# A change to a kernel

A Trainium2 kernel in raw Bass. Each change is traced through the code before it is run; then its result is given, and at the end why.

## The inputs

From the reference program:

~~~python
kernel_name = 'mk_flamingo_gated_d4_seqx_r8_aca9c9'
~~~

The reference program's inputs, by name, type and shape:

~~~text
x: float32 [16, 128, 128]
ctx_768: float32 [16, 77, 96]
g_xattn: float32 [4]
g_ffn: float32 [4]
L0_xattn_wq: float32 [128, 128]
L0_xattn_bq: float32 [128]
L0_xattn_wk: float32 [96, 128]
L0_xattn_bk: float32 [128]
L0_xattn_wv: float32 [96, 128]
L0_xattn_bv: float32 [128]
L0_xattn_wo: float32 [128, 128]
L0_xattn_bo: float32 [128]
L0_ffn_uzman_embeddings: float32 [8, 128]
L0_ffn_W1: float32 [8, 128, 512]
L0_ffn_b1: float32 [8, 512]
L0_ffn_W2: float32 [8, 512, 128]
L0_ffn_b2: float32 [8, 128]
L0_ffn_onbellek_durumu: float32 [8]
L1_xattn_Wq: float32 [128, 1024]
L1_xattn_Wk: float32 [96, 1024]
L1_xattn_Wv: float32 [96, 1024]
L1_xattn_Wo: float32 [1024, 128]
L1_xattn_bo: float32 [128]
L1_ffn_gate_w: float32 [128, 8]
L1_ffn_gate_b: float32 [8]
L1_ffn_expert_w: float32 [8, 128, 128]
L1_ffn_expert_b: float32 [8, 128]
L2_xattn_Wq: float32 [128, 128]
L2_xattn_bq: float32 [128]
L2_xattn_Wk: float32 [96, 128]
L2_xattn_bk: float32 [128]
L2_xattn_Wv: float32 [96, 128]
L2_xattn_bv: float32 [128]
L2_ffn_rms_w: float32 [128]
L2_ffn_gate_w: float32 [8, 128]
L2_ffn_W1: float32 [8, 128, 512]
L2_ffn_b1: float32 [8, 512]
L2_ffn_W2: float32 [8, 512, 128]
L2_ffn_b2: float32 [8, 128]
L3_xattn_Wq: float32 [128, 128]
L3_xattn_bq: float32 [128]
L3_xattn_Wk: float32 [96, 128]
L3_xattn_bk: float32 [128]
L3_xattn_Wv: float32 [96, 128]
L3_xattn_bv: float32 [128]
L3_xattn_Wo: float32 [128, 128]
L3_xattn_bo: float32 [128]
L3_ffn_W_fc: float32 [512, 128]
L3_ffn_ln_w: float32 [512]
L3_ffn_ln_b: float32 [512]
L3_ffn_W_proj: float32 [128, 512]
~~~

## The kernel

This version passes the check below. Parts that the changes do not touch are left out, as marked.

~~~python
from contextlib import ExitStack
import concourse.bass as bass
import numpy as np
from concourse import mybir
F32 = mybir.dt.float32
F32R = mybir.dt.float32r
ALU = mybir.AluOpType
ACT = mybir.ActivationFunctionType
AX = mybir.AxisListType
P = 128
B = 16
D = 128
SK = 77
SP = 78
DC = 96
GB = 4
NG = B // GB
GT = GB * P
# ... lines 19 to 24 left out
E = 8
HID = 512
NC_HID = HID // P
WCH = 2048
# ... lines 29 to 33 left out
C_NB = C_NA + 33
C_UP = C_NB + 33
# ... lines 36 to 65 left out
def build(nc, a, out):
    ctx = ExitStack()
    with ctx:
        def sem(name):
            return ctx.enter_context(nc.semaphore(name))
        def sems(prefix, *names):
            return type(prefix, (), {n: sem(f"{prefix}_{n}") for n in names})
        ps = ctx.enter_context(nc.psum_tensor("banks", [P, 8, 512], F32))
        top = [(nc.sbuf_base + 63) // 64 * 64]
        def place(name, shape, dt=F32, at=None):
            size = int(np.prod(shape[1:])) * 4
            offset = top[0] if at is None else at[0]
            t = nc.alloc_sbuf_tensor_at(name, shape, dt, offset=offset)
            size = (size + 63) // 64 * 64
            if at is None:
                top[0] += size
            else:
                at[0] += size
                at[1] = max(at[1], at[0])
            return t
# ... lines 86 to 88 left out
        xhi = place("xhi", [P, GT], F32R)
        xlo = place("xlo", [P, GT], F32R)
# ... lines 91 to 101 left out
        ones2 = place("ones2", [64, GT], F32R)
# ... lines 103 to 116 left out
        rraw = place("rraw", [P, 16])
# ... lines 118 to 120 left out
        rowb = place("rowb", [P, E])
        b2rep = place("b2rep", [GB * E, D])
        b2m_at = [top[0], top[0]]
        b2m = place("b2m", [GB * E, GB, D])
        b1 = place("b1", [P, E * NC_HID])
        rmsw = place("rmsw", [P, 1])
        cw = place("cw", [P, GB, E])
        cT = place("cT", [GB * E, P])
        cwT = [nc.alloc_sbuf_tensor_at("cwT_hi", [E, GT], F32R, offset=b2m_at[0]), place("cwT_lo", [E, GT], F32R)]
        sel = place("sel", [E, E], F32R)
# ... lines 131 to 137 stand in the diff
        lregion = [top[0], lend]
        v8 = place("v8", [P, GB * H * P + P], F32, lregion)
        top[0] = lregion[1]
        wregion = [top[0], top[0]]
        wb = [place("wb_hi", [P, 8, WCH // 2], F32R, wregion), place("wb_lo", [P, 8, WCH // 2], F32R, wregion)]
        wend = wregion[1]
        wregion = [top[0], wend]
        wo1 = place("wo1", [P, C1, D], F32, wregion)
        q1 = place("q1", [P, C1, GT], F32, wregion)
# ... lines 147 to 149 left out
        wregion = [top[0], wend]
# ... lines 151 to 157 left out
        top[0] = wend
        rden = place("rden", [P, H])
        s0 = top[0]
# ... lines 161 to 176 left out
        q2 = [place("q2_hi", [P, GT], F32R, s), place("q2_lo", [P, GT], F32R, s)]
# ... lines 178 to 183 left out
        acc = place("acc", [P, GT], F32, s)
        yw = [place("yw0", [P, GT], F32, s), place("yw1", [P, GT], F32, s)]
# ... lines 186 to 190 left out
        hgT = place("hgT", [P, 2, 4, P], F32, s)
        assert s[1] <= nc.sbuf_usable_end, (s[1], nc.sbuf_usable_end)
        print("SBUF used", s[1], "of", nc.sbuf_usable_end)
        ld = sems("loaded", "const", "x", "xrest", "ctx", "gate", "a", "r", "raw0", "raw1", "l1raw", "l1", "b", "l3")
        su = sems("setup", "braw", "zero", "dve", "tanh", "pe", "scratch", "plink", "vlink")
# ... lines 196 to 202 stand in the diff
        h1 = sems("head128", "w", "ctx", "qmm", "qhi", "q", "kmm", "khi", "k", "vmm", "v", "s", "max", "t", "nT",
                  "st", "exp", "o", "x", "big", "link")
        mx = sems("mixed", "w", "r", "d", "e", "c", "ct_mm", "ct", "b_mm", "xb", "o", "half", "x", "link")
        tn = sems("ternary", "sum", "gamma", "w", "wT_mm", "wT", "h", "act", "var", "rstd", "norm", "t_mm", "t",
                  "y", "x", "link")
        wr = sems("split", "big", "l1")
# ... lines 209 to 212 left out
        def f32(ap):
            return ap.bitcast(F32)
# ... lines 215 to 222 left out
        class Link:
            def __init__(self, eng, s_, per, step=0):
                self.eng, self.sem, self.per, self.step, self.n = eng, s_, per, step, 0
            def mark(self, ins):
                self.n += 1
                ins.then_inc(self.sem, 1)
            def wait(self, back=0):
                assert self.n > back
                self.eng.wait_ge(self.sem, self.step * self.per + self.n - back)
            def link(self, ins):
                self.mark(ins)
                self.wait()
            def end(self):
                assert self.n == self.per, (self.n, self.per)
        N_A = 9
        @block.sync
        def _(sp):
# ... lines 240 to 251 left out
            def load_experts(layer, i):
# ... lines 253 to 256 left out
                sp.dma_start(raw[i % 2][:, :].rearrange("p (e h) -> p e h", e=n), src)\
                  .then_inc((ld.raw0, ld.raw1)[i % 2], 16)
# ... lines 259 to 265 left out
            sp.dma_start(tg[:, 0, :], row(a["g_xattn"]).to_broadcast([P, 4])).then_inc(ld.gate, 16)
            sp.dma_start(tg[:, 1, :], row(a["g_ffn"]).to_broadcast([P, 4])).then_inc(ld.gate, 16)
            sp.dma_start(emb[:, 0, :], a["L0_ffn_uzman_embeddings"]).then_inc(ld.r, 16)
            sp.dma_start(rowb[:, :], row(a["L0_ffn_onbellek_durumu"]).to_broadcast([P, E])).then_inc(ld.r, 16)
# ... lines 270 to 284 left out
            sp.dma_start(raw[0][:, :], a["L1_xattn_Wq"]).then_inc(ld.l1raw, 16)
            for i, n in enumerate(("L1_xattn_Wk", "L1_xattn_Wv")):
                sp.wait_ge(wr.l1, i + 1)
                sp.dma_start(raw[0][0:DC, :], a[n]).then_inc(ld.l1raw, 16)
# ... lines 289 to 294 left out
            sp.dma_start(rraw[:, 0:E], a["L1_ffn_gate_w"]).then_inc(ld.r, 16)
            sp.dma_start(rowb[:, :], row(a["L1_ffn_gate_b"]).to_broadcast([P, E])).then_inc(ld.r, 16)
# ... lines 297 to 330 left out
        def _(pool):
            def rsqrt_front(n):
                pool.wait_ge(fr.var, n + 1)
                pool.tensor_tensor(rstd[:, :], vv[:, :], const[:, C_HALF:C_HALF + GB], ALU.pow).then_inc(fr.rstd, 1)
            def split_chunk(src, rows, hi, lo, links, done_, count):
                pool.tensor_copy(hi, src).then_inc(su.plink, 1)
                pool.wait_ge(su.plink, links)
                pool.tensor_tensor(lo, src, f32(hi), ALU.subtract).then_inc(done_, 1)
            def keys(G, b):
                if b == 0:
                    pool.wait_ge(h8.lo, 8 * G + 8)
# ... lines 342 to 346 left out
            def normalise(hs, G, b):
                for half in range(2):
                    pool.wait_ge(hs.rden, 2 * (4 * G + b) + half + 1)
                    e_ = sh[b % 2][:, 2 * half:2 * half + 2, :, :].rearrange("p u h t -> p (u h) t")
                    r_ = rd[b % 2][:, 8 * half:8 * half + 8].unsqueeze(2).to_broadcast([P, 8, SK])
# ... lines 352 to 370 left out
            for g in range(NG):
                rsqrt_front(g + 1)
                keys(g, 0)
                for b in range(GB):
# ... lines 375 to 377 left out
                    if b < 2:
                        i = 2 * g + b
                        pool.wait_ge((ld.raw0, ld.raw1)[b], 16 * (g + 1))
                        split_chunk(raw[b][:, :], P, wb[0][:, i, :], wb[1][:, i, :], i + 1, wr.big, i + 1)
            pool.wait_ge(ff.w_ss, 1)
            pool.tensor_tensor(emb_s[:, 1:2], emb_s[:, 0:1], const[0:E, C_PLUS:C_PLUS + 1], ALU.pow).then_inc(ff.w_rt, 1)
            def lengths(n):
                pool.wait_ge(ff.nn, n + 1)
                pool.tensor_tensor(rs[:, 1, :], rs[:, 0, :], const[:, C_PLUS:C_PLUS + GB], ALU.pow).then_inc(ff.rn, 1)
            def gather(G, experts_):
                for e in experts_:
                    pool.wait_ge(ff.yw, 8 * G + e + 1)
                    if e > 1:
                        pool.wait_ge(ff.acc, 7 * G + e - 1)
                    pool.tensor_tensor(acc[:, :], acc[:, :], yw[e % 2][:, :], ALU.add).then_inc(ff.acc, 1)
            lengths(0)
            for g in range(NG):
                rows = DC if g in (1, 2) else P
                pool.wait_ge(ld.l1raw, 16 * (g + 1))
                split_chunk(raw[0][0:rows, :], rows, l1w[0][0:rows, g, :], l1w[1][0:rows, g, :], 8 + g + 1, wr.l1, g + 1)
                gather(g, (1, 2))
                rsqrt_front(NG + g + 1)
                gather(g, (3,))
                lengths(g + 1)
                gather(g, (4, 5, 6, 7))
            wait_done(pool, "ff", 1)
            prob_scratch()
            pool.memset(v1[:, :, :, :], 0.0).then_inc(su.scratch, 1)
            with pool.Fori(0, NG) as g:
                rsqrt_front(g + 2 * NG + 1)
                for b in range(GB):
                    normalise(h64, g, b)
            with pool.Fori(0, NG) as g:
                rsqrt_front(g + 3 * NG + 1)
            wait_done(pool, "mx", 1)
            pool.memset(v2[:, :, D:D + 1], 1.0).then_inc(su.scratch, 1)
            values_scratch()
            with pool.Fori(0, NG) as g:
                rsqrt_front(g + 4 * NG + 1)
            with pool.Fori(0, NG) as g:
                gather(g + NG, (1, 2))
                rsqrt_front(g + 5 * NG + 1)
                gather(g + NG, (3, 4, 5, 6, 7))
            wait_done(pool, "ff", 2)
            prob_scratch()
            with pool.Fori(0, NG) as g:
                rsqrt_front(g + 6 * NG + 1)
                keys(g + NG, 0)
                for b in range(GB):
                    if b < GB - 1:
                        keys(g + NG, b + 1)
# ... lines 429 to 434 left out
        def _(act):
            def copy(o_, i_, **kw):
                return act.activation(o_, i_, ACT.Copy, **kw)
            def front(n):
                act.wait_ge(fr.xt, n + 1)
                copy(xhi[:, :], ps[:, 7, :]).then_inc(fr.hi, 1)
            def attend(hs, G, scale, outputs):
# ... lines 442 to 446 left out
                for i in range(GB + 2):
# ... lines 448 to 451 left out
                    if 1 <= i <= GB:
                        for u in range(4):
                            act.wait_ge(hs.t, 4 * (4 * G + i - 1) + u + 1)
                            copy(prob[0:SK, u, :], ps[0:SK, 2 + u, :]).then_inc(hs.pT, 1)
                    if i < GB:
                        exps(i, (2, 3))
            def heads8(run, phase):
                def prepare(g):
                    G = g + NG * run
                    for u in range(8):
                        act.wait_ge(h8.mm, 8 * G + u + 1)
                        bank = ps[:, u % 6, :]
                        if u < 4:
                            copy(q[:, u, :, :].rearrange("p b t -> p (b t)"), bank,
                                 scale=const[:, C_CQ:C_CQ + 1]).then_inc(h8.hi, 1)
                        else:
                            copy(k[:, u - 4, :, :].rearrange("p b t -> p (b t)"), bank[:, 0:GB * SP],
                                 scale=const[:, C_CK:C_CK + 1]).then_inc(h8.hi, 1)
                    front(g + NG * phase + 1)
                    act.wait_ge(h8.v_mm, G + 1)
                    for b in range(GB):
                        blocks = v8[:, b * H * P:b * H * P + H * (P + D8)].rearrange("p (h w) -> p h w", w=P + D8)
                        ins = copy(blocks[0:SK, :, 0:D8],
                                   ps[0:SK, 6, b * P:b * P + P].rearrange("p (h d) -> p h d", h=H))
                    ins.then_inc(h8.v, 1)
                def outputs(G, b):
                    act.wait_ge(h8.o, 4 * G + b + 1)
                    copy(oT8[:, :], ps[:, 6, 0:P]).then_inc(h8.oT, 1)
                prepare(0)
                with act.Fori(0, NG - 1) as g:
                    attend(h8, g + NG * run, D8 ** -0.5, outputs)
                    prepare(g + 1)
                attend(h8, NG - 1 + NG * run, D8 ** -0.5, outputs)
            def experts(run, phase, func):
                def tanh(n):
# ... lines 487 to 492 stand in the diff
                        act.wait_ge(ff.o, 8 * G + e + 1)
                        if e >= 3:
                            act.wait_ge(ff.acc, 7 * G + e - 2)
                        act.activation(yw[e % 2][:, :] if e else acc[:, :], ps[:, 4 + e % 2, :], ACT.Identity,
                                       bias=b2T[:, e:e + 1]).then_inc(ff.y, 1)
                    for u in range(E * NC_HID):
# ... lines 499 to 515 stand in the diff
                        act.wait_ge(h64.qmm, 8 * g + c + 1)
                        copy(q1[:, c, :], ps[:, c % 4, :]).then_inc(h64.q, 1)
                    for i in range(2 * GB):
                        act.wait_ge(h64.vmm, 8 * g + i + 1)
                        copy(v1[0:SK, i // 2, 8 * (i % 2):8 * (i % 2) + 8, :].rearrange("p h d -> p (h d)"),
                             ps[0:SK, i % 4, :]).then_inc(h64.v, 1)
                    front(g + 2 * NG + 1)
                def outputs(g, b):
                    for half in range(2):
                        act.wait_ge(h64.o, 2 * (4 * g + b) + half + 1)
                        copy(oT[:, 4 * half:4 * half + 4, :].rearrange("p c t -> p (c t)"), ps[:, 6 + half, :])\
# ... lines 527 to 532 left out
            def mixed():
                with act.Fori(0, NG) as g:
                    act.wait_ge(mx.d, g + 1)
                    act.activation(rt[:, 3, :, :], rt[:, 2, :, :], ACT.Exp).then_inc(mx.e, 1)
                    front(g + 3 * NG + 1)
            def head128():
                with act.Fori(0, NG) as g:
                    act.wait_ge(h1.qmm, g + 1)
                    copy(q2[0][:, :], ps[:, 0, :]).then_inc(h1.qhi, 1)
                    act.wait_ge(h1.kmm, g + 1)
                    copy(k2[0][:, :, :].rearrange("p b t -> p (b t)"), ps[:, 1, 0:GB * SP]).then_inc(h1.khi, 1)
                    act.wait_ge(h1.vmm, g + 1)
                    copy(v2[:, :, 0:D], ps[0:SK, 2, :].rearrange("p (b d) -> p b d", b=GB)).then_inc(h1.v, 1)
                    front(g + 4 * NG + 1)
                    act.wait_ge(h1.st, g + 1)
                    act.activation(prob[0:SK, 0, :], ps[0:SK, 5, :], ACT.Exp).then_inc(h1.exp, 1)
            def ternary():
                with act.Fori(0, NG) as g:
# ... lines 551 to 553 left out
                    front(g + 7 * NG + 1)
# ... lines 555 to 560 left out
            act.wait_ge(ld.gate, 32)
            act.activation(tg[:, :, :], tg[:, :, :], ACT.Tanh).then_inc(su.tanh, 1)
# ... lines 563 to 583 left out
        def _(pe):
# ... lines 585 to 589 left out
            def front(n):
                pe.wait_ge(fr.xn, n + 1)
                for t in range(GB):
                    ins = pe.transpose(ps[:, 7, t * P:t * P + P], xn[:, t, :], idn)
                ins.then_inc(fr.xt, 1)
# ... lines 595 to 626 left out
            def heads8(run, phase):
# ... lines 628 to 630 left out
                def blocks(g):
                    G = g + NG * run
                    pe.wait_ge(fr.lo, g + NG * phase + 1)
                    pe.wait_ge(h8.ctx, G + 1)
                    for u in range(8):
                        if u >= 6:
                            pe.wait_ge(h8.lo, 8 * G + u - 5)
                        cols = slice(4 * (u % 4), 4 * (u % 4) + 4)
                        if u < 4:
                            o_ = ps[:, u % 6, :]
# ... lines 641 to 656 left out
                def scores(G, b, u):
                    if b == 0 and u == 0:
                        pe.wait_ge(h8.lo, 8 * G + 8)
# ... lines 660 to 684 left out
            def experts(run, phase):
# ... lines 686 to 688 left out
                else:
                    pe.wait_ge(ff.w_ss, 2)
                for j in range(1 if run else 2):
                    ins = pe.transpose(ps[:, 6, 8 * j:8 * j + E], emb[:, 2 * j, :], const[0:E, C_ID:C_ID + E])
                ins.then_inc(ff.w_mm, 1)
# ... lines 694 to 696 left out
                else:
                    pe.wait_ge(wr.big, 8)
                def logits(n_):
                    pe.wait_ge(fr.lo, n_ + 1)
                    n = E if run else 2 * E
# ... lines 702 to 707 stand in the diff
                    R = g + (NG + 1) * run
                    def up(e):
                        for c in range(NC_HID):
                            u = e * NC_HID + c
                            if u >= 4:
                                pe.wait_ge(ff.act, 32 * G + u - 3)
                            split3(ps[:, u % 4, :],
# ... lines 715 to 724 stand in the diff
                        o_ = ps[:, 4 + e % 2, :]
                        for c in range(NC_HID):
                            w_ = [z[:, 4 + e // 2, (4 * (e % 2) + c) * P:(4 * (e % 2) + c) * P + P] for z in wb]
                            pe.matmul(o_, w_[0], hhi[e % 2][:, c, :], start=(c == 0), stop=False)
                            pe.matmul(o_, w_[1], hhi[e % 2][:, c, :], start=False, stop=False)
# ... lines 730 to 749 stand in the diff
                        ins = pe.transpose(ps[:, 7, t * P:t * P + P], acc[:, t * P:t * P + P], idn)
                    ins.then_inc(ff.sum, 1)
            def heads64():
                wait_done(pe, "ff", 1)
                pe.wait_ge(ld.l1, 32)
                pe.wait_ge(wr.l1, 4)
                pe.wait_ge(su.scratch, 4)
                def blocks(g):
                    pe.wait_ge(fr.lo, g + 2 * NG + 1)
                    pe.wait_ge(h64.ctx, g + 1)
                    ct = tuple(c_[0:DC, :, :].rearrange("p b t -> p (b t)") for c_ in (chi, clo))
                    for c in range(C1):
# ... lines 762 to 766 left out
                        split3(ps[:, 4 + c % 2, 0:GB * SP], tuple(w_[0:DC, 1, c * P:c * P + P] for w_ in l1w), ct)\
# ... lines 768 to 775 left out
                def scores(g, b, u):
                    if b == 0 and u == 0:
                        pe.wait_ge(h64.k, 8 * g + 8)
                        pe.wait_ge(h64.v, 8 * g + 8)
                        pe.wait_ge(fr.lo, g + 2 * NG + 2)
# ... lines 781 to 808 left out
            def mixed():
                wait_done(pe, "h64", 1)
                pe.wait_ge(mx.w, 1)
                with pe.Fori(0, NG) as g:
                    pe.wait_ge(fr.lo, g + 3 * NG + 1)
# ... lines 814 to 823 left out
                    pe.transpose(ps[0:GB * E, 6, 0:P], cw[:, :, :].rearrange("p t e -> p (t e)"), idn)\
                        .then_inc(mx.ct_mm, 1)
                    half_(0)
                    pe.wait_ge(mx.ct, g + 1)
# ... lines 828 to 831 left out
            def head128():
# ... lines 833 to 835 left out
                with pe.Fori(0, NG) as g:
                    pe.wait_ge(fr.lo, g + 4 * NG + 1)
# ... lines 838 to 857 left out
                    for b in range(GB):
                        o_ = ps[0:SK, 5, b * P:b * P + P]
# ... lines 860 to 870 left out
            def ternary():
# ... lines 872 to 881 left out
                with pe.Fori(0, NG) as g:
                    pe.wait_ge(fr.lo, g + 7 * NG + 1)
                    for t in range(GB):
                        w_ = wf[:, :, :].rearrange("p c h -> p (c h)")
                        pe.matmul(ps[:, t, :], xhi[:, t * P:t * P + P], w_, start=True, stop=False)
                        pe.matmul(ps[:, t, :], xlo[:, t * P:t * P + P], w_, start=False, stop=True).then_inc(tn.h, 1)
# ... lines 888 to 916 left out
        def _(dve):
            def over(ap, n=E):
                return ap.unsqueeze(2).to_broadcast([P, GB, n])
            def along(col, n=E):
                return const[:, col:col + n].unsqueeze(1).to_broadcast([P, GB, n])
# ... lines 922 to 935 left out
            def front_a(gn, n):
                lk = Link(dve, fr.link, 11, n)
                for t in range(GB):
                    lk.mark(dve.bn_stats(st[:, t, :], x[:, bass.ds(gn * GB + t, 1), :].rearrange("p o d -> p (o d)")))
                variance(lk, st, D, mv[:, :, 0], mv[:, :, 1])
                dve.tensor_scalar(vv[:, :], mv[:, :, 1], const[:, bass.ds(n + C_NA, 1)], const[:, bass.ds(n + C_NB, 1)],
                                  ALU.mult, ALU.add).then_inc(fr.var, 1)
                lk.end()
            def front_b(gn, n):
                dve.wait_ge(fr.rstd, n + 1)
# ... lines 946 to 948 left out
                ins.then_inc(fr.xn, 1)
            def front_c(n):
                dve.wait_ge(fr.hi, n + 1)
                dve.tensor_tensor(xlo[:, :], ps[:, 7, :], f32(xhi[:, :]), ALU.subtract).then_inc(fr.lo, 1)
            def stage(lk, g, rows, s_):
# ... lines 954 to 956 left out
                dve.tensor_tensor(clo[0:rows, :, :], c_, f32(chi[0:rows, :, :]), ALU.subtract).then_inc(s_, 1)
            sl = Link(dve, su.vlink, 0)
            def add_to_x(tile_, w, in_, scalar, s_):
                xt = x[:, bass.ds(tile_, w), :].rearrange("p o d -> p (o d)")
                dve.scalar_tensor_tensor(out=xt, in0=in_, scalar=scalar, in1=xt, op0=ALU.mult, op1=ALU.add).then_inc(s_, 1)
            def attend(hs, G, add, prepare=None):
                for i in range(GB + 2):
                    if i < GB:
                        n = 4 * (4 * G + i)
                        for pair in range(2):
# ... lines 967 to 971 left out
                            for u in (2 * pair, 2 * pair + 1):
                                s_ = ps[:, u % 2, 0:4 * SP].rearrange("p (h t) -> p h t", h=4)[:, :, 0:SK]
                                dve.wait_ge(hs.max, n + u + 1)
                                dve.tensor_tensor(sh[i % 2][:, u, :, :], s_,
                                                  top_s[:, 4 * u:4 * u + 4].unsqueeze(2).to_broadcast([P, 4, SK]),
                                                  ALU.subtract).then_inc(hs.sub, 1)
# ... lines 978 to 991 left out
            def heads8_weights(run):
# ... lines 993 to 1004 left out
                dve.tensor_tensor(wq[1][:, :, 0:3, :], rep(a_raw[:, 0, :], P), f32(wq[0][:, :, 0:3, :]), ALU.subtract)
                dve.tensor_tensor(wk[1][0:K1, :, 0:3, :], rep(a_raw[:, 1, :], K1), f32(wk[0][0:K1, :, 0:3, :]),
                                  ALU.subtract)
                dve.tensor_tensor(wv[1][0:K1, :], a_raw[0:K1, 2, :], f32(wv[0][0:K1, :]), ALU.subtract)
                dve.tensor_tensor(bq2[32:64, :, 0:3, :], rep(a_bq[:, :], 64)[32:64], f32(bq2[32:64, :, 0:3, :]),
                                  ALU.subtract).then_inc(h8.w, 1)
            def heads8(run, phase):
                layer = 3 * run
                heads8_weights(run)
                def blocks(g):
                    G = g + NG * run
                    n = g + NG * phase + 1
                    gn = next_group(g)
                    lk = Link(dve, h8.link, 1, G)
                    stage(lk, g, DC + 1, h8.ctx)
                    lk.end()
                    front_a(gn, n)
                    for u in range(8):
                        dve.wait_ge(h8.hi, 8 * G + u + 1)
                        t_, m, w = (q, C_MQ, GT) if u < 4 else (k, C_MK, GB * SP)
                        t_ = t_[:, u % 4, :, :].rearrange("p b t -> p (b t)")
                        dve.scalar_tensor_tensor(out=t_, in0=ps[:, u % 6, 0:w], scalar=const[:, m:m + 1], in1=f32(t_),
                                                 op0=ALU.mult, op1=ALU.add).then_inc(h8.lo, 1)
                        if u == 3:
                            front_b(gn, n)
                def add(G, b):
# ... lines 1031 to 1033 left out
                front_c(NG * phase + 1)
                with dve.Fori(0, NG - 1) as g:
                    attend(h8, g + NG * run, add, lambda: blocks(g + 1))
                    front_c(g + NG * phase + 2)
                attend(h8, NG - 1 + NG * run, add)
            def second_biases(s_):
                dve.tensor_tensor(b2m[:, :, :], b2rep[:, :].unsqueeze(1).to_broadcast([GB * E, GB, D]),
                                  const[0:GB * E, C_TM:C_TM + GB].unsqueeze(2).to_broadcast([GB * E, GB, D]),
                                  ALU.mult).then_inc(s_, 1)
            def split_small(hi, lo, src):
                sl.link(dve.tensor_copy(hi, src))
                return dve.tensor_tensor(lo, src, f32(hi), ALU.subtract)
            def first_best(lk, s_, best, hit, tie, one):
                lk.link(dve.tensor_reduce(best, s_, AX.X, ALU.max))
                lk.link(dve.tensor_tensor(hit, s_, over(best), ALU.is_equal))
# ... lines 1049 to 1077 stand in the diff
                dve.wait_ge(ff.tanh, n + 1)
                lk.mark(dve.tensor_scalar(S[2], S[9], 0.5, 0.5, ALU.mult, ALU.add))
                lk.link(dve.tensor_scalar(S[3], S[9], -0.5, 0.5, ALU.mult, ALU.add))
                lk.mark(dve.tensor_tensor(R[7], R[9], over(S[3]), ALU.mult))
# ... lines 1082 to 1096 stand in the diff
                dve.wait_ge(ff.tanh, n + 1)
                lk.mark(dve.tensor_scalar(R[6], R[3], 1.0, None, ALU.add))
                lk.link(dve.tensor_scalar(R[7], R[3], -1.0, 1.0, ALU.mult, ALU.add))
                lk.link(dve.reciprocal(R[8], R[7]))
                lk.link(dve.tensor_tensor(R[9], R[6], R[8], ALU.mult))
                lk.link(dve.tensor_reduce(S[2], R[9], AX.X, ALU.add))
                lk.link(dve.reciprocal(S[3], S[2]))
                lk.link(dve.tensor_tensor(R[10], R[5], over(S[3]), ALU.mult))
                dve.tensor_scalar(cw[:, :, :], R[10], gate, None, ALU.mult).then_inc(ff.c, 1)
            def experts(run, phase):
                layer = 2 * run
                gate = tg[:, 1, layer:layer + 1]
                dve.wait_ge(ld.r, 16 * (13 if run else 4))
                n_ = E if run else 2 * E
                if not run:
                    sl.link(dve.tensor_tensor(emb[:, 1, :], emb[:, 0, :], emb[:, 0, :], ALU.mult))
                    dve.tensor_reduce(emb_s[:, 0:1], emb[:, 1, :], AX.X, ALU.add).then_inc(ff.w_ss, 1)
                    dve.wait_ge(ff.w_rt, 1)
                    sl.link(dve.tensor_scalar(emb_s[:, 2:3], emb_s[:, 1:2], 1e-8, None, ALU.add))
                    sl.link(dve.reciprocal(emb_s[:, 3:4], emb_s[:, 2:3]))
                    dve.tensor_scalar(emb[:, 2, :], emb[:, 0, :], emb_s[:, 3:4], None, ALU.mult).then_inc(ff.w_ss, 1)
                    sl.link(dve.tensor_scalar(rowb[:, :], rowb[:, :], 0.1, None, ALU.mult))
                dve.wait_ge(ff.w_mm, run + 1)
                if run:
                    sl.link(dve.tensor_scalar(rraw[:, 0:n_], ps[:, 6, 0:n_], rmsw[:, 0:1], None, ALU.mult))
                else:
                    sl.link(dve.tensor_copy(rraw[:, 0:n_], ps[:, 6, 0:n_]))
                split_small(rwt[0][:, 0:n_], rwt[1][:, 0:n_], rraw[:, 0:n_])
                sl.wait()
                dve.tensor_copy(sel[:, :], const[0:E, C_ID:C_ID + E])\
                   .then_inc(ff.w, 1)
                def squares(n):
                    if not run:
                        dve.tensor_tensor(rs[:, 2, :], mv[:, :, 1], rstd[:, :], ALU.mult).then_inc(ff.sq, 1)
# ... lines 1131 to 1145 stand in the diff
                    n = g + NG * phase + 1
                    gn = next_group(g)
                    R = g + (NG + 1) * run
                    def split(e):
                        if e >= 2:
                            dve.wait_ge(ff.o, 8 * G + e - 1)
                        for c in range(NC_HID):
                            u = NC_HID * e + c
                            dve.wait_ge(ff.act, 32 * G + u + 1)
                            dve.tensor_tensor(hlo[e % 2][:, c, :], hf[:, u % 4, :], f32(hhi[e % 2][:, c, :]),
                                              ALU.subtract).then_inc(ff.split, 1)
# ... lines 1157 to 1189 stand in the diff
                xt = x[:, bass.ds(g * GB, GB), :].rearrange("p t d -> p (t d)")
                dve.tensor_tensor(xt, xt, ps[:, 6, :], ALU.add).then_inc(s_, 1)
            def heads64():
                def blocks(g):
                    n = g + 2 * NG + 1
                    gn = next_group(g)
                    lk = Link(dve, h64.link, 1, g)
                    stage(lk, g, DC, h64.ctx)
                    lk.end()
                    front_a(gn, n)
                    for c in range(C1):
# ... lines 1201 to 1203 left out
                        if c == 1:
                            front_b(gn, n)
                def add(g, b):
# ... lines 1207 to 1209 left out
                front_c(2 * NG + 1)
                with dve.Fori(0, NG - 1) as g:
                    attend(h64, g, add, lambda: blocks(g + 1))
                    front_c(g + 2 * NG + 2)
                attend(h64, NG - 1, add)
            def mixed():
                dve.wait_ge(ld.r, 16 * 10)
                split_small(rwt[0][:, 0:E], rwt[1][:, 0:E], rraw[:, 0:E])
                second_biases(mx.w)
                R = [rt[:, i, :, :] for i in range(12)]
                S = [rs[:, i, :] for i in range(12)]
                with dve.Fori(0, NG) as g:
                    n = g + 3 * NG + 1
                    gn = next_group(g)
                    lk = Link(dve, mx.link, 36, g)
                    front_a(gn, n)
                    dve.wait_ge(mx.r, g + 1)
                    o_ = ps[:, 6, 0:GB * 16].rearrange("p (t e) -> p t e", e=16)[:, :, 0:E]
                    lk.link(dve.tensor_tensor(R[0], o_, rowb[:, :].unsqueeze(1).to_broadcast([P, GB, E]), ALU.add))
                    lk.link(dve.tensor_reduce(S[0], R[0], AX.X, ALU.max))
                    dve.tensor_tensor(R[2], R[0], over(S[0]), ALU.subtract).then_inc(mx.d, 1)
                    front_b(gn, n)
                    dve.wait_ge(mx.e, g + 1)
                    lk.link(dve.tensor_reduce(S[1], R[3], AX.X, ALU.add))
# ... lines 1234 to 1243 left out
                    dve.wait_ge(mx.ct_mm, g + 1)
                    dve.tensor_copy(cT[:, :], ps[0:GB * E, 6, 0:P]).then_inc(mx.ct, 1)
                    add_rows(g, mx.b_mm, g, mx.xb)
                    for i in range(2):
                        for e in range(4):
                            for t in range(GB):
# ... lines 1250 to 1257 left out
                                xt = x[:, bass.ds(g * GB + t, 1), :].rearrange("p o d -> p (o d)")
                                ins = dve.scalar_tensor_tensor(out=xt, in0=ps[:, t, e * P:e * P + P],
# ... lines 1260 to 1267 left out
            def head128():
# ... lines 1269 to 1277 left out
                dve.tensor_tensor(b_bq2[32:64, :], b_bq[32:64, :], f32(b_bq2[32:64, :]), ALU.subtract).then_inc(h1.w, 1)
                sl.wait()
                with dve.Fori(0, NG) as g:
                    n = g + 4 * NG + 1
                    gn = next_group(g)
# ... lines 1283 to 1286 left out
                    dve.tensor_tensor(q2[1][:, :], ps[:, 0, :], f32(q2[0][:, :]), ALU.subtract).then_inc(h1.q, 1)
                    dve.wait_ge(h1.khi, g + 1)
                    dve.tensor_tensor(k2[1][:, :, :].rearrange("p b t -> p (b t)"), ps[:, 1, 0:GB * SP],
                                      f32(k2[0][:, :, :]).rearrange("p b t -> p (b t)"), ALU.subtract).then_inc(h1.k, 1)
                    front_b(gn, n)
                    dve.wait_ge(h1.s, g + 1)
                    dve.tensor_reduce(nm2[:, :].unsqueeze(2),
                                      ps[:, 3, 0:GB * SP].rearrange("p (b t) -> p b t", b=GB)[:, :, 0:SK],
                                      AX.X, ALU.max, negate=True).then_inc(h1.max, 1)
# ... lines 1296 to 1298 left out
                    for b in range(2):
                        i = g * 2 + b
                        hi, lo = (t_[:, bass.ds(i, 1), :].rearrange("p o n -> p (o n)") for t_ in wb)
                        dve.wait_ge((ld.raw0, ld.raw1)[b], 16 * (g + NG + 1))
                        lk.link(dve.tensor_scalar(raw[b][:, :], raw[b][:, :], scal[:, bass.ds(i, 1)], None, ALU.mult))
                        lk.link(dve.tensor_scalar(hi, raw[b][:, :], 1.0, None, ALU.mult))
                        dve.tensor_tensor(lo, raw[b][:, :], f32(hi), ALU.subtract).then_inc(h1.big, 1)
# ... lines 1306 to 1311 left out
                    for b in range(GB):
                        xt = x[:, bass.ds(g * GB + b, 1), :].rearrange("p o d -> p (o d)")
                        o_ = ps[:, (6, 0)[b // 2], (b % 2) * (D + 1):(b % 2) * (D + 1) + D]
                        ins = dve.scalar_tensor_tensor(out=xt, in0=o_, scalar=rden[:, 4 + b:5 + b], in1=xt,
# ... lines 1316 to 1318 left out
            def ternary():
# ... lines 1320 to 1328 left out
                for j, w_ in enumerate((wfr, wpr)):
                    wv_ = w_[:, :, :].rearrange("p c d -> p (c d)")
                    sl.link(dve.tensor_scalar(hg[:, j, :], wv_, ta[:, 14 + j:15 + j], None, ALU.is_lt))
                    ins = dve.scalar_tensor_tensor(out=wv_, in0=wv_, scalar=ta[:, 12 + j:13 + j], in1=hg[:, j, :],
# ... lines 1333 to 1338 left out
                with dve.Fori(0, NG) as g:
                    n = g + 7 * NG + 1
                    gn = next_group(g)
# ... lines 1342 to 1348 left out
                    dve.tensor_scalar(ta[:, 0:4], mh[:, 1, :], 1e-5, None, ALU.add).then_inc(tn.var, 1)
                    dve.wait_ge(tn.rstd, g + 1)
                    for t in range(GB):
                        dve.tensor_scalar(hg[:, t, :], hg[:, t, :], mh[:, 0, t:t + 1], ta[:, 4 + t:5 + t],
                                          ALU.subtract, ALU.mult).then_inc(tn.norm, 1)
# ... lines 1354 to 1363 left out
            for i in range(4):
                o_ = ps[0:DC, i, 0:GB * SP].rearrange("p (b t) -> p b t", b=GB)[:, :, 0:SK]
                dve.tensor_copy(ctxT[0:DC, GB * i:GB * i + GB, 0:SK], o_).then_inc(su.dve, 1)
# ... lines 1367 to 1369 left out
            dve.wait_ge(su.tanh, 1)
# ... lines 1371 to 1401 left out
~~~

## The check

Each version is built for the chip and then run in the instruction-level simulator with its race detector on. The run must end, and the outputs must be finite and agree with the reference within bounds. A version can fail by a data race, a semaphore race, a deadlock, NaN or inf, wrong values, a read of memory that it has not written, or a refusal by the build. The simulator fills memory that was never written with NaN and refuses most reads of bytes that still belong to an earlier tile. The race detector takes semaphore waits and drains, with what follows from them, as order. Queue order serves between TensorE's matmuls and transposes, except in the row-tile case below; on another engine it does not order a compute instruction's write after an earlier compute instruction's read, whatever the distance. It also counts as data races, when nothing orders them, two engines on one PSUM bank and 32-partition quadrant, reads included; two matmuls from different row tiles of one tiling mode into one bank and quadrant; and two Pool instructions in which different Q7 cores both read or both write the same 16 partitions, the cores being counted from each operand's start partition. A wait on an engine's compute instruction covers its earlier compute instructions. Most reads of SBUF or PSUM bytes last written under another tensor's name are refused, padding included.

## Change 1, to the kernel above

~~~diff
--- before.py
+++ after.py
@@ -131,7 +131,9 @@
         b2T = place("b2T", [P, E])
         rt = place("rt", [P, 12, GB, E])
         rs = place("rs", [P, 12, GB])
-        raw = [place("raw0", [P, WCH // 2]), place("raw1", [P, WCH // 2])]
+        raw = [place("raw0", [P, WCH // 2])]
+        xf = nc.alloc_sbuf_tensor_at("xf", [P, GT], F32, offset=top[0])
+        raw.append(place("raw1", [P, WCH // 2]))
         lregion = [top[0], top[0]]
         l1w = [place("l1w_hi", [P, 4, INNER], F32R, lregion), place("l1w_lo", [P, 4, INNER], F32R, lregion)]
         lend = lregion[1]
@@ -196,7 +198,7 @@
         fr = sems("front", "link", "var", "rstd", "xn", "xt", "hi", "lo")
         h8 = sems("heads8", "w", "ctx", "mm", "hi", "lo", "v_mm", "v", "kbd", "s", "max", "sub", "exp", "den", "rden",
                   "prob", "t", "pT", "o", "oT", "y", "x", "link")
-        ff = sems("experts", "w_mm", "w_ss", "w_rt", "w", "r", "read", "read_hi", "sq", "nn", "rn", "d", "tanh", "c", "ct_mm", "ct",
+        ff = sems("experts", "w_mm", "w_ss", "w_rt", "w", "r", "read", "read_hi", "xf", "sq", "nn", "rn", "d", "tanh", "c", "ct_mm", "ct",
                   "h", "act", "split", "o", "y", "yw", "acc", "sum", "x", "link", "link1", "link2", "link3")
         h64 = sems("heads64", "ctx", "qmm", "kmm", "vmm", "q", "k", "v", "s", "max", "sub", "exp", "den", "rden",
                    "prob", "t", "pT", "o", "oT", "y", "x", "link")
@@ -487,6 +489,7 @@
                     act.wait_ge(ff.d, n + 1)
                     t_ = (rt[:, 3, :, :], rt[:, 2, :, :]) if run else (rs[:, 9, :], rs[:, 8, :])
                     act.activation(t_[0], t_[1], ACT.Tanh, scale=0.5).then_inc(ff.tanh, 1)
+                tanh(run * (NG + 1))
                 with act.Fori(0, NG) as g:
                     G = g + NG * run
                     def output(e):
@@ -499,17 +502,20 @@
                         e, c = u // NC_HID, u % NC_HID
                         if e >= 2 and c == 0:
                             output(e - 2)
-                        if e == 1 and c == 0:
-                            tanh(g + run * (NG + 1))
+                        if e == 6 and c == 0:
+                            act.wait_ge(fr.xt, g + NG * phase + 2)
+                            copy(xf[:, :], ps[:, 7, :]).then_inc(ff.xf, 1)
                         act.wait_ge(ff.h, 32 * G + u + 1)
                         act.activation(hhi[e % 2][:, c, :], ps[:, u % 4, :], func, bias=b1[:, u:u + 1])
                         if u >= 4:
                             act.wait_ge(ff.split, 32 * G + u - 3)
                         act.activation(hf[:, u % 4, :], ps[:, u % 4, :], func, bias=b1[:, u:u + 1])\
                            .then_inc(ff.act, 1)
-                    front(g + NG * phase + 1)
+                    act.wait_ge(ff.xf, G + 1)
+                    copy(xhi[:, :], xf[:, :]).then_inc(fr.hi, 1)
                     output(E - 2)
                     output(E - 1)
+                    tanh(g + run * (NG + 1) + 1)
             def heads64():
                 def prepare(g):
                     for c in range(C1):
@@ -702,6 +708,13 @@
                     for t in range(GB):
                         ins = split3(ps[:, 7, t * 16:t * 16 + n], tokens(xT, t), tuple(w_[:, 0:n] for w_ in rwt))
                     ins.then_inc(ff.r, 1)
+                def logits_ahead(G):
+                    pe.wait_ge(ff.xf, G + 1)
+                    n = E if run else 2 * E
+                    for t in range(GB):
+                        ins = pe.matmul(ps[:, 7, t * 16:t * 16 + n], xf[:, t * P:t * P + P], rraw[:, 0:n],
+                                        start=True, stop=True)
+                    ins.then_inc(ff.r, 1)
                 logits(NG * phase)
                 with pe.Fori(0, NG) as g:
                     G = g + NG * run
@@ -715,10 +728,12 @@
                                    tuple(w_[:, e // 2, (u % 8) * P:(u % 8) * P + P] for w_ in wb), xT)\
                                 .then_inc(ff.h, 1)
                     def down(e):
-                        if e:
+                        if e == E - 1:
+                            pe.wait_ge(ff.split, 32 * G + 4 * e + 4)
+                        elif e:
                             pe.wait_ge(ff.yw, 8 * G + e)
                         for j in range(2):
-                            pe.matmul(ps[:, 6, :], sel[:, e:e + 1].to_broadcast([E, P]), cwT[j][:, :], start=(j == 0), stop=(j == 1))
+                            pe.matmul(ps[:, 0 if e == E - 1 else 6, :], sel[:, e:e + 1].to_broadcast([E, P]), cwT[j][:, :], start=(j == 0), stop=(j == 1))
                         pe.wait_ge(ff.split, 32 * G + 4 * e + 4)
                         if e >= 2:
                             pe.wait_ge(ff.y, 8 * G + e - 1)
@@ -730,20 +745,21 @@
                             ins = pe.matmul(o_, w_[0], hlo[e % 2][:, c, :], start=False, stop=(c == NC_HID - 1))
                         ins.then_inc(ff.o, 1)
                     up(0)
-                    up(1)
-                    pe.wait_ge(ff.c, G + 1)
+                    pe.wait_ge(ff.c, R + 1)
                     for t in range(GB):
                         ins = pe.transpose(ps[0:E, 6, t * P:t * P + P], cw[:, t, :], idn)
                     ins.then_inc(ff.ct_mm, 1)
+                    up(1)
                     up(2)
                     pe.wait_ge(ff.ct, G + 1)
                     for e in range(E):
                         down(e)
                         if 1 <= e < E - 2:
                             up(e + 2)
-                        if e == E - 3:
+                        if e == 3:
                             front(g + NG * phase + 1)
-                    logits(g + NG * phase + 1)
+                        if e == 4:
+                            logits_ahead(G)
                     pe.wait_ge(ff.acc, 7 * G + 7)
                     pe.wait_ge(ff.read, R + 2)
                     for t in range(GB):
@@ -1049,29 +1065,34 @@
                 lk.link(dve.tensor_tensor(hit, hit, along(C_DOWN), ALU.mult))
                 lk.link(dve.tensor_reduce(tie, hit, AX.X, ALU.max))
                 lk.link(dve.tensor_tensor(one, hit, over(tie), ALU.is_equal))
-            def route_top2(lk, n):
+            def route_top2(lk, n, part):
                 R = [rt[:, i, :, :] for i in range(12)]
                 S = [rs[:, i, :] for i in range(12)]
-                dve.wait_ge(ff.r, n + 1)
-                o_ = ps[:, 7, 0:GB * 16].rearrange("p (t e) -> p t e", e=16)
-                dve.tensor_copy(R[2], o_[:, :, 0:E])
-                dve.tensor_copy(R[1], o_[:, :, E:2 * E]).then_inc(ff.read, 1)
-                dve.wait_ge(ff.rn, n + 1)
-                lk.link(dve.tensor_scalar(S[4], S[1], 1e-8, None, ALU.add))
-                lk.link(dve.reciprocal(S[5], S[4]))
-                dve.wait_ge(ff.read, n + 1)
-                lk.link(dve.tensor_tensor(R[0], R[1], over(S[5]), ALU.mult))
-                lk.mark(dve.tensor_tensor(R[1], R[0], rowb[:, :].unsqueeze(1).to_broadcast([P, GB, E]), ALU.add))
-                lk.link(dve.tensor_reduce(S[6], R[2], AX.X, ALU.min))
-                lk.link(dve.tensor_tensor(R[3], R[2], over(S[6]), ALU.is_equal))
-                lk.link(dve.tensor_tensor(R[4], R[3], along(C_UP), ALU.mult))
-                lk.link(dve.tensor_reduce(S[7], R[4], AX.X, ALU.max))
-                lk.link(dve.tensor_tensor(R[5], R[4], over(S[7]), ALU.is_equal))
-                lk.link(dve.scalar_tensor_tensor(out=R[6], in0=R[5], scalar=-1e30, in1=R[1], op0=ALU.mult, op1=ALU.add))
-                first_best(lk, R[6], S[10], R[7], S[11], R[9])
-                lk.link(dve.scalar_tensor_tensor(out=R[10], in0=R[9], scalar=-3e30, in1=R[6], op0=ALU.mult, op1=ALU.add))
-                first_best(lk, R[10], S[6], R[3], S[7], R[11])
-                dve.tensor_tensor(S[8], S[6], S[10], ALU.subtract).then_inc(ff.d, 1)
+                if part == 0:
+                    dve.wait_ge(ff.r, n + 1)
+                    o_ = ps[:, 7, 0:GB * 16].rearrange("p (t e) -> p t e", e=16)
+                    dve.tensor_copy(R[2], o_[:, :, 0:E])
+                    dve.tensor_copy(R[1], o_[:, :, E:2 * E]).then_inc(ff.read, 1)
+                    dve.wait_ge(ff.rn, n + 1)
+                    lk.link(dve.tensor_scalar(S[4], S[1], 1e-8, None, ALU.add))
+                    lk.link(dve.reciprocal(S[5], S[4]))
+                    dve.wait_ge(ff.read, n + 1)
+                    lk.link(dve.tensor_tensor(R[0], R[1], over(S[5]), ALU.mult))
+                    lk.mark(dve.tensor_tensor(R[1], R[0], rowb[:, :].unsqueeze(1).to_broadcast([P, GB, E]), ALU.add))
+                    lk.link(dve.tensor_reduce(S[6], R[2], AX.X, ALU.min))
+                    lk.link(dve.tensor_tensor(R[3], R[2], over(S[6]), ALU.is_equal))
+                    lk.link(dve.tensor_tensor(R[4], R[3], along(C_UP), ALU.mult))
+                    lk.link(dve.tensor_reduce(S[7], R[4], AX.X, ALU.max))
+                elif part == 1:
+                    lk.link(dve.tensor_tensor(R[5], R[4], over(S[7]), ALU.is_equal))
+                    lk.link(dve.scalar_tensor_tensor(out=R[6], in0=R[5], scalar=-1e30, in1=R[1], op0=ALU.mult,
+                                                     op1=ALU.add))
+                    first_best(lk, R[6], S[10], R[7], S[11], R[9])
+                else:
+                    lk.link(dve.scalar_tensor_tensor(out=R[10], in0=R[9], scalar=-3e30, in1=R[6], op0=ALU.mult,
+                                                     op1=ALU.add))
+                    first_best(lk, R[10], S[6], R[3], S[7], R[11])
+                    dve.tensor_tensor(S[8], S[6], S[10], ALU.subtract).then_inc(ff.d, 1)
             def weigh_top2(lk, n, gate):
                 R = [rt[:, i, :, :] for i in range(12)]
                 S = [rs[:, i, :] for i in range(12)]
@@ -1082,15 +1103,18 @@
                 lk.link(dve.tensor_tensor(R[8], R[11], over(S[2]), ALU.mult))
                 lk.link(dve.tensor_tensor(R[0], R[7], R[8], ALU.add))
                 dve.tensor_scalar(cw[:, :, :], R[0], gate, None, ALU.mult).then_inc(ff.c, 1)
-            def route_top1(lk, n):
+            def route_top1(lk, n, part):
                 R = [rt[:, i, :, :] for i in range(12)]
                 S = [rs[:, i, :] for i in range(12)]
-                dve.wait_ge(ff.r, n + 1)
-                o_ = ps[:, 7, 0:GB * 16].rearrange("p (t e) -> p t e", e=16)
-                dve.tensor_copy(R[0], o_[:, :, 0:E]).then_inc(ff.read, 1)
-                dve.wait_ge(ff.read, n + 1)
-                first_best(lk, R[0], S[0], R[1], S[1], R[5])
-                dve.tensor_tensor(R[2], R[0], over(S[0]), ALU.subtract).then_inc(ff.d, 1)
+                if part == 0:
+                    dve.wait_ge(ff.r, n + 1)
+                    o_ = ps[:, 7, 0:GB * 16].rearrange("p (t e) -> p t e", e=16)
+                    dve.tensor_copy(R[0], o_[:, :, 0:E]).then_inc(ff.read, 1)
+                elif part == 1:
+                    dve.wait_ge(ff.read, n + 1)
+                    first_best(lk, R[0], S[0], R[1], S[1], R[5])
+                else:
+                    dve.tensor_tensor(R[2], R[0], over(S[0]), ALU.subtract).then_inc(ff.d, 1)
             def weigh_top1(lk, n, gate):
                 R = [rt[:, i, :, :] for i in range(12)]
                 S = [rs[:, i, :] for i in range(12)]
@@ -1131,15 +1155,20 @@
                         dve.wait_ge(ff.sq, n + 1)
                         dve.scalar_tensor_tensor(out=rs[:, 0, :], in0=rs[:, 2, :], scalar=float(D), in1=rstd[:, :],
                                                  op0=ALU.mult, op1=ALU.mult).then_inc(ff.nn, 1)
-                def route(lk, n):
-                    (route_top1 if run else route_top2)(lk, n)
+                def route(lk, n, part):
+                    (route_top1 if run else route_top2)(lk, n, part)
                 weigh = weigh_top1 if run else weigh_top2
                 s_link = (ff.link, ff.link1)[run]
                 s_link2 = (ff.link2, ff.link3)[run]
                 PER, PER2 = ((21, 5), (5, 7))[run]
                 squares(0)
+                R0 = run * (NG + 1)
                 lk = Link(dve, s_link, PER, 0)
-                route(lk, run * (NG + 1))
+                for part in range(3):
+                    route(lk, R0, part)
+                lk.end()
+                lk = Link(dve, s_link2, PER2, 0)
+                weigh(lk, R0, gate)
                 lk.end()
                 with dve.Fori(0, NG) as g:
                     G = g + NG * run
@@ -1157,33 +1186,36 @@
                     def weighted(e):
                         dve.wait_ge(ff.y, 8 * G + e + 1)
                         y_ = yw[e % 2] if e else acc
-                        dve.tensor_tensor(y_[:, :], y_[:, :], ps[:, 6, :], ALU.mult).then_inc(ff.yw, 1)
+                        dve.tensor_tensor(y_[:, :], y_[:, :], ps[:, 0 if e == E - 1 else 6, :], ALU.mult).then_inc(ff.yw, 1)
                     split(0)
-                    lk = Link(dve, s_link2, PER2, g)
-                    weigh(lk, G, gate)
-                    lk.end()
                     dve.wait_ge(ff.ct_mm, G + 1)
                     dve.tensor_copy(cwT[0][:, :], ps[0:E, 6, :]).then_inc(ff.read_hi, 1)
-                    split(1)
                     dve.wait_ge(ff.read_hi, G + 1)
                     dve.tensor_tensor(cwT[1][:, :], ps[0:E, 6, :], f32(cwT[0][:, :]), ALU.subtract).then_inc(ff.ct, 1)
+                    split(1)
                     weighted(0)
+                    lk = Link(dve, s_link, PER, g + 1)
                     for e in range(2, E):
                         split(e)
+                        if e == 2:
+                            front_a(gn, n)
                         if e == 3:
-                            front_a(gn, n)
-                        if e == 5:
                             front_b(gn, n)
                             squares(g + 1)
                         if e == E - 1:
-                            front_c(n)
+                            dve.wait_ge(fr.hi, n + 1)
+                            dve.tensor_tensor(xlo[:, :], xf[:, :], f32(xhi[:, :]), ALU.subtract).then_inc(fr.lo, 1)
                         weighted(e - 1)
+                        if e >= E - 2:
+                            route(lk, R + 1, e - E + 2)
                     weighted(E - 1)
-                    lk = Link(dve, s_link, PER, g + 1)
-                    route(lk, R + 1)
+                    route(lk, R + 1, 2)
+                    lk.end()
                     dve.wait_ge(ff.sum, G + 1)
                     xt = x[:, bass.ds(g * GB, GB), :].rearrange("p t d -> p (t d)")
                     dve.tensor_tensor(xt, xt, ps[:, 7, :], ALU.add).then_inc(ff.x, 1)
+                    lk = Link(dve, s_link2, PER2, g + 1)
+                    weigh(lk, R + 1, gate)
                     lk.end()
             def add_rows(g, s_mm, G, s_):
                 dve.wait_ge(s_mm, G + 1)
~~~

### Trace

1. The hunks, in order.
 - Allocation: `raw1` keeps its place, and `xf` [P, GT] F32 (2048 bytes) is laid over its first half.
 - Semaphores: `ff` gains `xf`.
 - ACT `experts`: the tanh moves to a prologue and to the end of each trip. At e == 6 bank 7 is copied to `xf`, and `xhi` is then made from `xf`.
 - PE: `logits_ahead` does plain F32 matmuls of `xf` and `rraw` into bank 7. `down(7)` broadcasts into bank 0. The `cw` transposes move before `up(1)` and wait `ff.c` at R + 1. `front` moves from e == 5 to e == 3, and the logits run at e == 4.
 - DVE routing: `route_top2` and `route_top1` are cut into three parts.
 - DVE loop: `weigh` moves to the prologue and the tail. `front_a` moves from e == 3 to e == 2, and `front_b` with `squares` from e == 5 to e == 3. `front_c` becomes an inline read of `xf`. Routing parts 0 and 1 run at e == 6 and 7, and part 2 after `weighted(7)`.
 - The Pool block has no hunk.

2. Allocation. `xf` is given `offset=top[0]` just before `place("raw1", ...)`, so total space does not grow. `raw1` was last read by Pool's `split_chunk` before `wr.big` reached 8, and PE waits `wr.big` 8 in run 0. Does a DMA refill `raw1` for the second expert layer while `xf` is live? The SP lines that would place it are left out, so this stays undecided. Each read of `xf` follows a write under the name `xf`.

3. Link counts. Splitting `route_top2` removes no `link` or `mark`. Part 0 has eight (two, then two, then four). Part 1 has two plus the `first_best` calls, and part 2 has one plus `first_best`. With the five visible calls in `first_best`, part 0 is `S[4]`, `S[5]`, `R[0]`, `R[1]`, `S[6]`, `R[3]`, `R[4]`, `S[7]` = 8, part 1 is 2 + 5 = 7, and part 2 is 1 + 5 = 6. The sum is 21 = PER, so `lk.end()` holds. For run 1 the one `first_best` gives 5. The builder's assertions pass.

4. The prologue, run 0. PE's `logits(NG * phase)` raises `ff.r`. DVE runs parts 0 to 2 and raises `ff.d` to 1. ACT's new `tanh(0)` waits `ff.d` 1 and raises `ff.tanh`. `weigh(lk, R0, gate)` waits `ff.tanh` 1 and raises `ff.c` to 1. PE waits `ff.c` at R + 1 = 1 with g = 0. This handover closes, since ACT has nothing ahead of that tanh that needs the loop.

5. The start of trip g = 0. PE does `up(0)`, transposes `cw` into bank 6, then `up(1)` and `up(2)`. DVE does `split(0)`, reads bank 6 into `cwT[0]` and `cwT[1]`, raises `ff.ct`, then does `split(1)` and `weighted(0)`. The early banks 0 to 3 are released by ACT's `ff.act`. ACT performs `output(0)` before hidden block 2, and PE's `down(0)` needs `ff.ct` 1 and `ff.split` 4, both already due. `ff.yw` therefore reaches 1.

6. DVE at e = 2. `split(2)` waits `ff.o` 1 and the hidden values of expert 2. `front_a(gn, n)` raises `fr.var`, and `weighted(1)` raises `ff.yw` to 2. `front_a` waits on no other engine in its printed lines, so DVE reaches e = 3.

7. DVE at e = 3. The order in the new code is `split(3)`, then `front_b(gn, n)` and `squares(g + 1)`, then `weighted(e - 1)`, which is `weighted(2)`. `front_b` opens with `dve.wait_ge(fr.rstd, n + 1)`. So the third `ff.yw` of this trip comes only after `fr.rstd` has reached n + 1. Who raises `fr.rstd` for this n, and what does that engine wait for first?

8. The raise is Pool's. `rsqrt_front(n)` waits `fr.var` n + 1 and then increments `fr.rstd` once. In Pool's printed loop for run 0 the order is `split_chunk`, `gather(g, (1, 2))`, `rsqrt_front(NG + g + 1)`, `gather(g, (3,))`, `lengths(g + 1)`. `gather` for e = 2 does `pool.wait_ge(ff.yw, 8 * G + e + 1)`, which at G = 0 is `ff.yw` >= 3.

9. With numbers for g = 0, taking the expert phase as 1 to agree with Pool's `NG + g + 1`: n = 5. DVE waits `fr.rstd` >= 6. Pool's earlier calls cover n = 0 to 4, so the count stands at 5; the call for n = 0 is in left-out lines, but the one-increment-per-n scheme fixes the total. The sixth increment is `rsqrt_front(5)`, queued behind the wait `ff.yw` >= 3. `ff.yw` stands at 2 and is raised only by `weighted`, whose next call sits behind DVE's wait.

10. Could something break the ring? The Trainium skill (PSUM) states that VectorE and GpSimdE queues are strict FIFO, so neither wait is passed by. No hunk moves `rsqrt_front` ahead of `gather(g, (1, 2))`. In the old order `front_b` stood at e == 5, after `weighted(0)` to `weighted(3)`, so `ff.yw` was already 4 and Pool's wait at 3 was met. The move to e == 3 crosses exactly that threshold.

11. Consequences. PE's `front` after `down(3)` waits `fr.xn`, and `down(3)` itself waits `ff.yw` 3, so PE stops too. ACT then starves on `ff.h`. Run 1 has the same Pool order, but is never reached.

12. The rest, briefly. `down(7)` into bank 0 waits for all of expert 7's splits, which read `hf` after ACT's last reads of banks 0 to 3. `logits_ahead` overwrites bank 7 only after `ff.xf`, hence after ACT's copy. F32 stationary and moving operands match in type. `rraw` is written by DVE before `ff.w`. None of these is reached in the first trip.

13. Weighing: the cycle of DVE on `fr.rstd` 6 and Pool on `ff.yw` 3 is met on every schedule in the first expert trip, before the first write of `xf`. The undecided refill of `raw1` is only possible and its deciding lines are unseen. The forecast is a deadlock.

Verdict before the run: it deadlocks (chance of passing: 3 in 100).

### Result

The version deadlocked.

~~~text
DeadlockException: Deadlock detected!
simulate(): machine quiescent with 14 timeline(s) still parked — deadlock:
  Core 0: DVE waits for PL, PL waits for DVE.
  The program has branches, so an instruction said to be still to come may never run.
  Core 0: DVE is stuck at I-6215 (TensorScalarPtr, kernel.py:963): front_rstd (Sem123) is 5 and must be >= 6. PL I-421 (TensorTensor, kernel.py:336) would add 1, but comes 2 instructions after I-418, where PL is stuck; 9 more instructions would add to it.
  Core 0: PL is stuck at I-418 (EventSemaphore, just before kernel.py:394): experts_yw (Sem171) is 2 and must be >= 3. DVE I-6099 (TensorTensor, kernel.py:1189) adds 1 on each pass of its loop, a
~~~

## Trying a fix

Steps 7 to 10 found it: DVE's front_rstd 5 of 6 waits on Pool's rsqrt_front, queued behind Pool's gather wait, experts_yw 2 of 3. With `front_b` kept ahead of `weighted(2)`, the repair must raise rstd before gather's second wait, in both runs. Moving the Pool call keeps front_b at e == 3.

~~~diff
--- before.py
+++ after.py
@@ -398,6 +398,6 @@
                 pool.wait_ge(ld.l1raw, 16 * (g + 1))
                 split_chunk(raw[0][0:rows, :], rows, l1w[0][0:rows, g, :], l1w[1][0:rows, g, :], 8 + g + 1, wr.l1, g + 1)
+                rsqrt_front(NG + g + 1)
                 gather(g, (1, 2))
-                rsqrt_front(NG + g + 1)
                 gather(g, (3,))
                 lengths(g + 1)
@@ -418,6 +418,6 @@
                 rsqrt_front(g + 4 * NG + 1)
             with pool.Fori(0, NG) as g:
+                rsqrt_front(g + 5 * NG + 1)
                 gather(g + NG, (1, 2))
-                rsqrt_front(g + 5 * NG + 1)
                 gather(g + NG, (3, 4, 5, 6, 7))
             wait_done(pool, "ff", 2)
~~~

DVE raises fr.var in front_a before weighted(1), so Pool can raise fr.rstd without needing any ff.yw of the trip; front_b passes and weighted(2) then feeds gather. Each semaphore gets as many increments as before, and no space is added. The remaining risk is a fault behind the deadlock: SP lines that are left out may refill raw1 while xf is live, or touch rraw before logits_ahead has read it. The printed handovers otherwise close, so a pass is more likely than not. Chance of passing: 66 in 100.

The patched version passed the check.

The run confirms that the cycle is gone and that nothing behind it fails the check; it was not run on a chip. Neither hunk was tested alone, but the printed code shows that the second is needed too: in the other expert run DVE's `front_b` also stands before `weighted(2)`, and without the hunk Pool's `rsqrt_front` would be queued behind the wait for that product. The patch cures the fault and keeps `front_b` at `e == 3`. It gives up no part of the change, and `fr.var` already comes before the second `ff.yw`. The `raw1` and `rraw` risks were guesses at left-out lines.

## Why change 1 failed

The deciding rule comes from the code: two waits deadlock when each awaited increment is queued behind the other wait. Before the change, `front_b` stood at `e == 5`, after `weighted(3)`, so Pool's gather had what it needed. The Trainium skill's hang guide (Debugging Trainium Hangs) names unsatisfiable semaphore waits as a cause, so a chip would hang as well (not run).

The trace in hindsight. The forecast was right, and steps 7 to 10 decided it. Step 11 is false in "ACT then starves on `ff.h`". PE finishes `down(2)` and `up(4)` before it stops in `down(3)`. ACT therefore completes expert 4, and at e = 5, c = 0 it enters `output(3)`, which waits `ff.o` >= 4 while `ff.o` is 3.

The phase value 1 in step 9 and the n = 0 call rested on left-out lines, and the printed counts agree with them. Step 2's doubt over a refill of `raw1` is settled for the simulator only: the patched version keeps `xf` there and passes.

To carry over. When a wait in a loop is moved earlier, count what its own engine has signalled by that point, then check that the engine raising the awaited semaphore does not first wait for a later signal in its in-order queue.
